# A change to a kernel

A Trainium2 kernel in raw Bass. Each change is traced through the code before it is run; then its result is given, and at the end why.

## The inputs

From the reference program:

~~~python
kernel_name = 'mk_decoder_preln_d1_seqx_r4_8e9115'
~~~

The reference program's inputs, by name, type and shape:

~~~text
x: float32 [2, 1024, 256]
ctx_1024: float32 [2, 77, 256]
L0_attn_Wc_down: float32 [256, 128]
L0_attn_Wq_up: float32 [128, 256]
L0_attn_Wkv_up: float32 [128, 32]
L0_attn_Wc_proj: float32 [256, 256]
L0_xattn_W_qkv: float32 [256, 768]
L0_xattn_b_qkv: float32 [768]
L0_xattn_W_out: float32 [256, 256]
L0_xattn_b_out: float32 [256]
L0_ffn_gate_w: float32 [14, 256]
L0_ffn_w1: float32 [14, 256, 512]
L0_ffn_b1: float32 [14, 512]
L0_ffn_w2: float32 [14, 512, 256]
L0_ffn_b2: float32 [14, 256]
~~~

## The kernel

This version passes the check below. Parts that the changes do not touch are left out, as marked.

~~~python
from contextlib import ExitStack
import concourse.bass as bass
from concourse import mybir
ALU = mybir.AluOpType
ACT = mybir.ActivationFunctionType
BF16 = mybir.dt.bfloat16
F16 = mybir.dt.float16
U32 = mybir.dt.uint32
I32 = mybir.dt.int32
F32 = mybir.dt.float32
AX_X = mybir.AxisListType.X
P = 128
EPS = 1e-5
# ... lines 14 to 20 stand in the diff
    S = ctx_in.shape[1]
    E, _, F = w1.shape
    HD = w_kvup.shape[1] // 2
    H = D // HD
    LAT = w_down.shape[1]
    C = D // P
    FC = F // P
    NT = T // P
    N = B * NT
    KQ = SPLIT * HD
    KM = KQ + 3
# ... lines 32 to 47 stand in the diff
    assert T * B <= 2048
    with ExitStack() as stack:
        def sb(name, shape, dt=F32):
            return stack.enter_context(nc.sbuf_tensor(name, shape, dt))
        def sem(name):
            return stack.enter_context(nc.semaphore(name))
        ps = stack.enter_context(nc.psum_tensor("ps", [P, 8, 512], F32))
        def bank(k):
            return ps[:, k, :]
        X = sb("X", [P, N, D])
        WORDS = E * 2 * WPE
        BIGBUF = sb("BIGBUF", [P, WORDS])
        taken = [0]
        def place(shape, dt=F32, src=None):
# ... lines 62 to 85 stand in the diff
        bkv = place([2 * D])[0:1]
        wqkvup = place([D + 2 * HD])
        wproj = place([C, D])
        KVF = place([4, 2 * HD])
# ... lines 90 to 97 stand in the diff
        ARENA = sb("ARENA", [P, E * D])
# ... lines 99 to 101 left out
        STG = sb("STG", [P, 2 * WPE])
# ... lines 103 to 114 stand in the diff
        bqrow = place([D], src=XN3)[0:1]
        assert taken[0] <= 3 * 4 * D
        taken[0] = 3 * 4 * D
        V2X = place([B, H, 32], src=XN3)[0:S]
        raw_at = 2 * 512
        qupraw = STG[:, raw_at:raw_at + D]
        wqraw = STG[:, raw_at + D:raw_at + (1 + C) * D].rearrange("p (c n) -> p c n", c=C)
        bqraw = STG[0:1, raw_at + (1 + C) * D:raw_at + (2 + C) * D]
        def by_dim(columns):
            return columns.rearrange("p (h d) -> p d h", h=H)
        def turned(columns):
            return columns.rearrange("p (d h) -> p d h", h=H)
        bqc = sb("bqc", [P, C])
        wout = sb("wout", [P, C, D])
        bout = sb("bout", [P, D])
        gateT = sb("gateT", [P, C, E])
# ... lines 131 to 136 stand in the diff
        onesb = sb("onesb", [P, P], BF16)
        ones1 = sb("ones1", [1, P])
# ... lines 139 to 150 stand in the diff
        scratch_act = sb("scratch_act", [P, 2])
# ... lines 152 to 173 left out
        tiles = sb("tiles", [P, E])
# ... lines 175 to 179 left out
        taken[0] = 0
        place_of = place([N, E], src=XT)
        levels = place([E, LEVELS], src=XT)
        taken[0] = N * E
# ... lines 184 to 187 left out
        index = sb("index", [P, NX], U32)
# ... lines 189 to 207 left out
        YS = XN[:, 4:6, :]
        HF = XT[:, 0, :].rearrange("p (a f) -> p a f", a=2)
        H16 = [piece.bitcast(F16).rearrange("p (h f) -> p h f", h=2)
# ... lines 211 to 217 stand in the diff
        filled, rows_ready = sem("filled"), sem("rows_ready")
        consts, w_loaded, s_small, ctx_loaded = sem("consts"), sem("w_loaded"), sem("small_loaded"), sem("ctx_loaded")
        x_loaded = [sem("x_loaded_%d" % c) for c in range(NC)]
# ... lines 221 to 227 stand in the diff
        ct_ready, kv2_ready, kx2_ready, kt2_ready = sem("ct_ready"), sem("kv2_ready"), sem("kx2_ready"), sem("kt2_ready")
        bias_added = sem("bias_added")
        nm_ready, mp_ready, mt_ready = sem("nm_ready"), sem("mp_ready"), sem("mt_ready")
        mrows = [sem("mrows_%d" % a) for a in range(4)]
        st_full, p_ready, pv_done = sem("st_full"), sem("p_ready"), sem("pv_done")
# ... lines 233 to 240 stand in the diff
        GROUPS = N // 2
        BY_POOL = GROUPS - 2
        b2_loaded, x3_stored = sem("b2_loaded"), sem("x3_stored")
        ranked, slot_ready, te_ready = sem("ranked"), sem("slot_ready"), sem("te_ready")
        inverse_ready, inverted, index_ready = sem("inverse_ready"), sem("inverted"), sem("index_ready")
        xg_loaded = [sem("xg_loaded_even"), sem("xg_loaded_odd")]
        e = {k: sem("e_" + k) for k in """xg_transposed xh_ready xl_ready up_done act_ready hh_ready hl_ready down_done
            y_half y_ready""".split()}
# ... lines 249 to 254 left out
        preps = [(kind, c) for kind in "SX" for c in range(NC)]
        prep_at = {p: m for m, p in enumerate(preps)}
        self_preps = [m for m, (kind, _) in enumerate(preps) if kind == "S"]
        number = {item: n for n, item in enumerate(items)}
        def where(n):
            kind, t = items[n]
            return kind, t, t // NT, t % NT, t // 4, (t % 4) * P
# ... lines 262 to 275 stand in the diff
            return 2 if kind == "S" and t % NT >= 4 else 1
# ... lines 277 to 295 stand in the diff
                lead, turn = (5.0, 3.4) if items[n][0] == "S" else (3.6, 2.3)
                cur = min(cur, begin[n] - lead)
                put += [(cur + 0.01, ("mp", n, 0)), (begin[n] - turn, ("mt", n, 0))]
# ... lines 299 to 331 left out
            z = done[number[("S", N - 1)]]
            put.append((z + 10.3, ("rc", 0, 0)))
            for k, (at, high) in enumerate(ROUND_AT):
# ... lines 335 to 341 stand in the diff
                    (end + 5.3, ("low", E - 3, 1)), (end + 6.0, ("low", E - 2, 0)), (end + 6.1, ("low", E - 2, 1))]
            put.sort(key=lambda o: o[0])
            out, moved, home, before, users, at = [], set(), {}, {}, [None] * RING_BANKS, 0
            for _, o in put:
                if o in moved:
                    continue
                if o[0] in RING_KINDS + TAIL_KINDS:
                    width = max_tiles(o[1])[o[2]][5] if o[0] == "max" else 1
                    if at + width > RING_BANKS:
                        at = 0
# ... lines 352 to 357 left out
                    at = (at + width) % RING_BANKS
# ... lines 359 to 366 left out
        order, ring_home, ring_before = schedule()
# ... lines 368 to 371 left out
        def ring_free(o):
            if o[0] in TAIL_KINDS:
                return {"ytr": yn_ready, "yt": yt_ready, "proj": x1_ready}[o[0]], o[1] + 1
            if o[0] == "mt":
# ... lines 376 to 382 stand in the diff
        event_at, seen = {}, {}
        for kind, n, k in order:
            if kind == "ln1":
                event_at[("L", preps[n][1])] = len(event_at)
            elif kind == "stat":
                what, t = items[n]
# ... lines 389 to 394 left out
        def last_stat(n):
            what, t = items[n]
            return n == max(number[(what, 4 * (t // 4) + i)] for i in range(4))
        unit_at, quad_at = {}, {}
# ... lines 399 to 406 left out
        def _(sp):
# ... lines 408 to 412 left out
            for b in range(B):
                sp.dma_start(CX[:, b, :], ctx_in[b]).then_inc(ctx_loaded, 16)
            for q in credited:
                sp.sem_inc(q, CREDIT)
            for kind, n, k in order:
# ... lines 418 to 443 stand in the diff
                                 w1[slot_].rearrange("(c p) f -> p c f", p=P)).then_inc(raw_loaded[a], 16)
                    sp.dma_start(STAGES[a][:, WPE:2 * WPE].rearrange("p (c f) -> p c f", c=FC),
                                 w2[slot_].rearrange("(c p) f -> p c f", p=P)).then_inc(raw_loaded[a], 16)
            sp.wait_ge(inverted, 1)
# ... lines 448 to 465 left out
        def _(pool):
            chain = [0]
            def link(ins):
                chain[0] += 1
                ins.then_inc(pool_chain, 1)
                pool.wait_ge(pool_chain, chain[0])
# ... lines 472 to 477 stand in the diff
            link(nc.gpsimd.affine_select(out=mask_ts[:], in_=mask_ts[:], compare_op=ALU.is_ge, fill=BIG, base=0,
                                         pattern=[[-1, P]], channel_multiplier=1))
            link(nc.gpsimd.memset(mask_st[:], 0.0))
# ... lines 481 to 488 stand in the diff
            nc.gpsimd.memset(V2X[:, :, :, HV:32], 0.0).then_inc(filled, 1)
            def router_constants():
# ... lines 491 to 501 left out
                                        pattern=[[1, E], [-1, E]], channel_multiplier=0)
# ... lines 503 to 530 stand in the diff
                        ins = nc.gpsimd.tensor_tensor(X[:, t, :], X[:, t, :], bout[:], ALU.add)
# ... lines 532 to 536 left out
                elif kind == "mp":
# ... lines 538 to 552 stand in the diff
                pool.wait_ge(e["y_ready"], CREDIT + j + 1)
# ... lines 554 to 571 left out
        def _(act):
# ... lines 573 to 580 left out
            act.dma_start(wqkv[:, :, D:3 * D], w_qkv.rearrange("(c p) n -> p c n", p=P)[:, :, D:3 * D]).then_inc(s_small, 16)
            act.dma_start(bkv, b_qkv[D:3 * D].rearrange("(a n) -> a n", a=1)).then_inc(s_small, 16)
            act.dma_start(bqraw, b_qkv[0:D].rearrange("(a n) -> a n", a=1)).then_inc(s_small, 16)
            act.dma_start(wout[:], w_out.rearrange("(c p) n -> p c n", p=P)).then_inc(s_small, 16)
            act.dma_start(bout[:], b_out.partition_broadcast(P)).then_inc(s_small, 16)
# ... lines 586 to 592 stand in the diff
                kind, n, k = o
                if kind == "xt":
# ... lines 595 to 607 left out
                elif kind == "q":
# ... lines 609 to 615 left out
                    else:
                        nc.scalar.copy(SPL[:, n % 2, 0, k, :], slot_of(o)).then_inc(h_ready, 1)
                elif kind == "kt":
                    full(o)
                    c = preps[n][1]
# ... lines 621 to 630 stand in the diff
                    used = B * C * S
                    nc.scalar.copy(CT[:], flat[:, 0:used].rearrange("p (b c s) -> p b c s", b=B, c=C)).then_inc(ct_ready, 1)
                    nc.scalar.copy(gateT[:], flat[:, used:used + C * E].rearrange("p (c e) -> p c e", c=C)).then_inc(ct_ready, 1)
                    nc.scalar.copy(b1T[:], flat[:, used + C * E:used + (C + FC) * E].rearrange("p (c e) -> p c e", c=FC)).then_inc(ct_ready, 1)
                    used += (C + FC) * E
# ... lines 636 to 660 stand in the diff
                        act.wait_ge(yf_turned, n - 1)
                    nc.scalar.copy(YF[:, n % 2, :], bank(PV_BANK)).then_inc(yf_ready, 1)
# ... lines 663 to 671 left out
                elif kind == "xd":
                    act.wait_ge(x3_ready, 4 * n + 4)
                    act.dma_start(XD.rearrange("(p n) d -> p n d", n=N)[:, 4 * n:4 * n + 4, :],
                                  XN3[:, 4 * n:4 * n + 4, :]).then_inc(x3_stored, 16)
                elif kind == "ex":
                    act.wait_ge(lg_ready, n + 1)
                    nc.scalar.activation(ex[:, 4 * n:4 * n + 4, :], lg[:, 4 * n:4 * n + 4, :], ACT.Exp).then_inc(ex_ready, 1)
                elif kind == "high":
# ... lines 680 to 696 stand in the diff
                                               ACT.Copy, scale=UP)
                    ins.then_inc(raw_high[a], 1)
            nc.scalar.activation(scratch_act[:, 0:1], ones_act[:], ACT.Gelu)
            def turn(u, c):
# ... lines 701 to 703 left out
                nc.scalar.activation(X16[:, c % 2, 0, :, :], bank(c % 2)[:, 0:D].rearrange("p (c t) -> p c t", c=C), ACT.Copy,
                                     scale=UP).then_inc(e["xh_ready"], 1)
# ... lines 706 to 733 left out
        def _(dve):
            chain = [0]
            def link(ins):
                chain[0] += 1
                ins.then_inc(dve_chain, 1)
                dve.wait_ge(dve_chain, chain[0])
# ... lines 740 to 780 left out
            for o in order:
# ... lines 782 to 789 left out
                elif kind == "xn":
                    what, c = preps[n]
                    dve.wait_ge(rstd_ready, power_at[event_of(n)] + 1)
                    if n >= 2:
                        dve.wait_ge(ring_full, full_at[("xt", n - 2, 1)])
                    for i in range(4):
                        t = 4 * c + i
                        nc.vector.tensor_scalar(XN[:, 4 * (n % 2) + i, :], X[:, t, :], mv3[:, t, 0:1], rstd3[:, t:t + 1],
                                                ALU.subtract, ALU.mult).then_inc(xn_ready, 1)
# ... lines 799 to 813 stand in the diff
                    dve.wait_ge(filled, 1)
                    if a >= 2:
                        dve.wait_ge(ring_full, full_at[("kt", self_preps[a - 2], 0)])
                    nc.vector.tensor_copy(KVF[:], slot_of(("kv", n, 0))[:, 0:4 * 2 * HD].rearrange("p (n d) -> p n d", n=4)).then_inc(kv_ready, 1)
# ... lines 818 to 831 stand in the diff
                    if k == 0 and n >= 4:
# ... lines 833 to 840 stand in the diff
                    if last and two:
                        dve.wait_ge(smax_free, nth(o))
                        nc.vector.tensor_tensor(nm[:, n % 4, :], nmx[:, n % 4, 0, :], nmx[:, n % 4, 1, :],
# ... lines 844 to 855 left out
                elif kind == "add":
                    what, t, b, i, c, col = where(n)
# ... lines 858 to 921 left out
            QUARTER = 2 * N // 4
# ... lines 923 to 1005 left out
        def _(pe):
# ... lines 1007 to 1010 left out
            for o in order:
# ... lines 1012 to 1050 left out
                elif kind == "kv":
                    for i in range(4):
                        ins = mm(slot_of(o)[:, i * 2 * HD:(i + 1) * 2 * HD], LT[:, i * P:(i + 1) * P], wqkvup[:, D:D + 2 * HD],
                                 start=i == 0, stop=i == 3, skip_group_check=True)
                    ins.then_inc(ring_full, 1)
                elif kind == "kt":
# ... lines 1057 to 1063 stand in the diff
                    pe.wait_ge(rows_ready, 2)
                    pe.wait_ge(s_small, 16 * 9)
                    flat = slot_of(o)
# ... lines 1067 to 1078 left out
                elif kind == "kv2":
                    pe.wait_ge(ct_ready, 4)
                    mm(slot_of(o)[0:S, :], ones1[0:1, 0:S], bkv, start=True, stop=False)
                    for c in range(C):
                        ins = mm(slot_of(o)[0:S, :], CT[:, n, c, :], wqkv[:, c, D:3 * D], start=False, stop=c == C - 1)
# ... lines 1084 to 1135 stand in the diff
                    pe.wait_ge(p_ready, q + 4)
                    if k == 0 and n >= 1:
# ... lines 1138 to 1150 stand in the diff
                    home = slot_of(o)
# ... lines 1152 to 1161 left out
                elif kind == "proj":
                    what = items[n][0]
# ... lines 1164 to 1223 left out
            def give(u, c, ex_, ahead=None):
# ... lines 1225 to 1235 left out
                        locate_first(ahead, f)
# ... lines 1237 to 1243 stand in the diff
            for f in range(FC):
# ... lines 1245 to 1280 left out
~~~

## The check

Each version is built for the chip and then run in the instruction-level simulator with its race detector on. The run must end, and the outputs must be finite and agree with the reference within bounds. A version can fail by a data race, a semaphore race, a deadlock, NaN or inf, wrong values, a read of memory that it has not written, or a refusal by the build. The simulator fills memory that was never written with NaN and refuses most reads of bytes that still belong to an earlier tile. The race detector takes semaphore waits and drains, with what follows from them, as order. Queue order serves between TensorE's matmuls and transposes, except in the row-tile case below; on another engine it does not order a compute instruction's write after an earlier compute instruction's read, whatever the distance. It also counts as data races, when nothing orders them, two engines on one PSUM bank and 32-partition quadrant, reads included; two matmuls from different row tiles of one tiling mode into one bank and quadrant; and two Pool instructions in which different Q7 cores both read or both write the same 16 partitions, the cores being counted from each operand's start partition. A wait on an engine's compute instruction covers its earlier compute instructions. Most reads of SBUF or PSUM bytes last written under another tensor's name are refused, padding included.

## Change 1, to the kernel above

~~~diff
--- before.py
+++ after.py
@@ -14,7 +14,8 @@
 CREDIT = 1
 BIG = -1.0e30
 UP = 64.0
-SPLIT = 6
+SPLIT = 3
+HALF = 64
 def decoder_layer(nc, x, ctx_in, w_down, w_qup, w_kvup, w_proj, w_qkv, b_qkv, w_out, b_out,
                   gate_w, w1, b1, w2, b2, out):
     B, T, D = x.shape
@@ -32,16 +33,17 @@
     HV = HD + 1
     HG = 4
     G = H // HG
-    SCALE = float(HD) ** -0.5
+    SCALE = float(HD) ** -0.5 / (UP * UP)
+    HH = H // 2
     SP = 80
     NX = (2 * T * B + E * (P - 1)) // P
     NX += (3 - NX) % 6
     LEVELS = T * B // P
     WPE = C * F
     assert LAT == P and WPE == FC * D and KQ <= 96 and HG * P == 512 and S <= SP
-    ROUNDS = ((8, 0), (11, 0), (10, 1), (0, 0), (1, 1), (12, 0), (13, 1), (2, 0), (3, 1), (4, 0), (5, 1), (6, 0), (7, 1), (9, 2))
-    ROUND_AT = ((0.3, 3.0), (4.7, 7.4), (6.7, 9.3), (9.0, 11.5), (11.0, 13.5), (13.2, 15.7), (15.2, 17.6), (17.3, 19.8),
-                (19.3, 21.8), (21.4, 24.3), (23.4, 26.2))
+    ROUNDS = ((4, 0), (5, 1), (13, 0), (8, 1), (9, 0), (11, 1), (10, 2), (12, 0), (0, 1), (1, 2), (2, 0), (3, 1), (6, 3), (7, 2))
+    ROUND_AT = ((-40.0, -35.0), (-32.0, -27.0), (-24.0, -19.0), (-8.0, 3.0), (-6.0, 5.4), (5.2, 8.4), (7.0, 10.6), (9.0, 13.0),
+                (11.4, 15.0), (13.4, 18.0), (16.0, 25.0))
     assert len(ROUNDS) == E
     CHUNK = 4 * P
     NC = N // 4
@@ -62,24 +64,25 @@
             count = 1
             for k in shape:
                 count *= k
-            words = count // 2 if dt == BF16 else count
+            words = count // 2 if dt in (BF16, F16) else count
             flat = BIGBUF[:] if src is None else src[:].rearrange("p n d -> p (n d)")
             piece = flat[:, taken[0]:taken[0] + words]
             taken[0] += words
             assert taken[0] <= flat.shape[1]
-            if dt == BF16:
-                piece = piece.bitcast(BF16)
+            if dt in (BF16, F16):
+                piece = piece.bitcast(dt)
             axes = "abcde"[:len(shape)]
             if len(shape) == 1:
                 return piece
             return piece.rearrange("p (%s) -> p %s" % (" ".join(axes), " ".join(axes)), **dict(zip(axes, shape)))
-        QT = place([NC, H, CHUNK], BF16)
-        KX = place([2, 4, KQ + 16], BF16)
-        KX2 = place([B, H, KQ + 16], BF16)[0:S]
-        KT = place([B, T], BF16)
+        QT = place([NC, HH, CHUNK], F16)
+        assert taken[0] == NC * 2 * WPE
+        taken[0] = 8 * 2 * WPE
+        KX = place([2, 4, 2 * HALF], F16)
+        KX2 = place([B, HH, 2 * HALF], F16)[0:S]
+        KT = place([B, T], F16)
         LT = place([CHUNK])
         wdown = place([C, LAT])
-        krest = place([4, HD])
         assert taken[0] <= 10 * 2 * WPE
         taken[0] = 10 * 2 * WPE
         wqkv = place([C, 3 * D])
@@ -90,8 +93,7 @@
         KV2 = place([B, 2 * D])[0:S]
         assert taken[0] <= 12 * 2 * WPE
         taken[0] = (E - 2) * 2 * WPE
-        SPL = place([2, 3, 2, CHUNK], BF16)
-        RR = place([2, CHUNK])
+        SPL = place([2, 2, 2, CHUNK], F16)
         W16 = BIGBUF[:].bitcast(F16).rearrange("p (e m h x) -> p e m h x", e=E, m=2, h=2)
         XN = sb("XN", [P, NT, D])
         XT = sb("XT", [P, C, T])
@@ -103,12 +105,11 @@
         RING = 8
         PRING = [PR[:, a, u, :] for a in range(3) for u in range(2)] + [STG[:, u * 512:(u + 1) * 512] for u in range(2)]
         YF = STG[:, 2 * 512:4 * 512].rearrange("p (a t) -> p a t", a=2)
-        STAGES = [BIGBUF[:, 9 * 2 * WPE:10 * 2 * WPE], XN[:].rearrange("p n d -> p (n d)"), STG[:]]
+        STAGES = [BIGBUF[:, 7 * 2 * WPE:8 * 2 * WPE], BIGBUF[:, 6 * 2 * WPE:7 * 2 * WPE], XN[:].rearrange("p n d -> p (n d)"), STG[:]]
         XN3 = sb("XN3", [P, N, D])
         taken[0] = 0
         CX = place([B, D], src=XN3)[0:S]
         CT = place([B, C, S], src=XN3)
-        krest2 = place([H, HD], src=XN3)[0:S]
         gaterow = place([D], src=XN3)[0:E]
         b1row = place([F], src=XN3)[0:E]
         VX = place([N, 32], src=XN3)
@@ -131,6 +132,7 @@
         b1T = sb("b1T", [P, FC, E])
         ident = sb("ident", [P, P])
         identb = sb("identb", [P, P], BF16)
+        identh = sb("identh", [P, P], F16)
         mask_ts = sb("mask_ts", [P, P], BF16)
         mask_st = sb("mask_st", [P, P], BF16)
         before = sb("before", [P, P], BF16)
@@ -139,12 +141,12 @@
         halfneg = sb("halfneg", [P, N])
         KTBUF = sb("KTBUF", [P, 1, B * H * SP // 2])
         taken[0] = 0
-        KT2 = place([B, H, SP], BF16, src=KTBUF)
+        KT2 = place([B, HH, SP], F16, src=KTBUF)
         nmx = sb("nmx", [P, 4, 2, H])
         nm = sb("nm", [P, 4, H])
         mrest = sb("mrest", [P, H])
-        MP = sb("MP", [P, 4, 3, H], BF16)
-        MT = sb("MT", [3 * H, 4, P], BF16)
+        MP = sb("MP", [P, 4, 2, 3, HH], F16)
+        MT = sb("MT", [3 * H, 4, P], F16)
         rinv = sb("rinv", [P, 2, H])
         YT = sb("YT", [P, 2, C, P])
         scratch = sb("scratch", [P, 1])
@@ -211,7 +213,7 @@
                for piece in (XT[:, 1, 0:F], XT[:, 1, F:2 * F], KTBUF[:, 0, 0:F])]
         RET = BIGBUF[:, 0:2 * N * D].rearrange("p (k n d) -> p k n d", k=2, n=N)
         FINAL = BIGBUF[:, 2 * N * D:3 * N * D].rearrange("p (n d) -> p n d", n=N)
-        QS = nc.dram_tensor("query_parts", (2 * NC, 3, D, CHUNK), BF16, kind="Internal").ap()
+        QS = nc.dram_tensor("query_parts", (2 * NC, 2, D, CHUNK), F16, kind="Internal").ap()
         XD = nc.dram_tensor("by_token", (N * P, D), F32, kind="Internal").ap()
         BACK = 2 * N * P
         YD = nc.dram_tensor("by_choice", (BACK + NX * P, D), F32, kind="Internal").ap()
@@ -221,7 +223,7 @@
         dve_chain, pool_chain = sem("dve_chain"), sem("pool_chain")
         ring_full, smax_free = sem("ring_full"), sem("smax_free")
         var_ready, rstd_ready, xn_ready, xt_ready = sem("var_ready"), sem("rstd_ready"), sem("xn_ready"), sem("xt_ready")
-        lt_ready, h_ready, r_ready, split_ready = sem("lt_ready"), sem("h_ready"), sem("r_ready"), sem("split_ready")
+        lt_ready, h_ready, split_ready = sem("lt_ready"), sem("h_ready"), sem("split_ready")
         qs_written = [sem("qs_written_even"), sem("qs_written_odd")]
         qt_loaded = [sem("qt_loaded_%d" % m) for m in range(2 * NC)]
         kv_ready, kx_ready, kt_ready = sem("kv_ready"), sem("kx_ready"), sem("kt_ready")
@@ -233,8 +235,8 @@
         yf_ready, yf_turned = sem("yf_ready"), sem("yf_turned")
         yn_ready, yn_transposed, yt_ready = sem("yn_ready"), sem("yn_transposed"), sem("yt_ready")
         proj_done, x1_ready = sem("proj_done"), sem("x1_ready")
-        raw_loaded = [sem("raw_loaded_%d" % a) for a in range(3)]
-        raw_high, raw_low = [sem("raw_high_%d" % a) for a in range(3)], [sem("raw_low_%d" % a) for a in range(3)]
+        raw_loaded = [sem("raw_loaded_%d" % a) for a in range(4)]
+        raw_high, raw_low = [sem("raw_high_%d" % a) for a in range(4)], [sem("raw_low_%d" % a) for a in range(4)]
         stored = sem("stored")
         x3_ready, xt3_ready, lg_ready, ex_ready, hot_ready = (sem("x3_ready"), sem("xt3_ready"), sem("lg_ready"), sem("ex_ready"),
                                                               sem("hot_ready"))
@@ -262,14 +264,14 @@
         def max_tiles(n):
             kind, t = items[n]
             if kind == "X":
-                return [(0, 6, 0, S, 0, 2), (12, 4, 0, S, 0, 1)]
+                return [(0, 6, 0, S, 0, 2), (6, 2, 0, S, 0, 2)]
             keys = (t % NT + 1) * P
             head = min(keys, 512)
             hb = 512 // head
-            tiles = [(h, hb, 0, head, 0, 2) for h in range(0, H, 2 * hb)]
+            tiles = [(h, hb, 0, head, 0, 2) for h in range(0, HH, hb)]
             if keys > 512:
                 hb = 512 // (keys - 512)
-                tiles += [(h, hb, 512, keys - 512, 1, 2) for h in range(0, H, 2 * hb)]
+                tiles += [(h, hb, 512, keys - 512, 1, 2) for h in range(0, HH, hb)]
             return tiles
         def chunks(n):
             kind, t = items[n]
@@ -277,19 +279,20 @@
         def quads(n):
             kind, t = items[n]
             return t % NT + 1 if kind == "S" else 1
-        USES = [sum(1 for _, other in ROUNDS if other == a) for a in range(3)]
+        USES = [sum(1 for _, other in ROUNDS if other == a) for a in range(4)]
         def use(n):
             return sum(1 for _, a in ROUNDS[:n] if a == ROUNDS[n][1])
         RING_KINDS = ("max", "mt", "xt", "lt", "q", "kv", "kt", "cx", "kv2", "k2t", "rx", "rl")
         TAIL_KINDS = ("ytr", "yt", "proj")
         RING_AT, RING_BANKS = 3, 4
         PV_BANK = 7
+        PLACE_OF = (0, 2, 1, 3)
         RATE = 2.4
         def schedule():
             flat = [(n, p) for n in range(2 * N) for p in range(2 * quads(n))]
             begin = {n: q for q, (n, p) in enumerate(flat) if p == 0}
             done = {n: q + 1 for q, (n, p) in enumerate(flat)}
-            put = [(q + 0.25 + 0.5 * u, ("st", n, 2 * p + u)) for q, (n, p) in enumerate(flat) for u in range(2)]
+            put = [(q + 0.5, ("st", n, p)) for q, (n, p) in enumerate(flat)]
             put += [(q + 1.95, ("pv", n, p // 2)) for q, (n, p) in enumerate(flat) if p % 2 == 1]
             need, cur = {}, len(flat)
             for n in reversed(range(2 * N)):
@@ -335,7 +338,7 @@
                 put += [(z + d, (what, k, h)) for d, what, h in
                         ((at, "load", 0), (high, "high", 0), (high + 0.5, "high", 1), (high + 1, "low", 0), (high + 1.5, "low", 1))]
             end = done[number[("X", N - 1)]]
-            put += [(z + 26.0, ("load", E - 3, 0)), (z + 27.8, ("load", E - 2, 0)), (end + 3.0, ("load", E - 1, 0)),
+            put += [(z + 18.0, ("load", E - 3, 0)), (end + 3.0, ("load", E - 2, 0)), (z + 22.0, ("load", E - 1, 0)),
                     (end + 0.5, ("high", E - 3, 0)), (end + 1.6, ("high", E - 3, 1)), (end + 2.2, ("high", E - 2, 0)),
                     (end + 3.1, ("high", E - 2, 1)), (end + 7.6, ("high", E - 1, 0)), (end + 7.7, ("high", E - 1, 1)),
                     (end + 1.0, ("rs", 0, 0)), (end + 1.5, ("low", E - 3, 0)), (end + 2.6, ("rs", 0, 1)),
@@ -376,7 +379,7 @@
                 return mt_ready, o[1] + 1
             if o[0] == "cx":
                 return ct_ready, 4
-            return {"max": smax_free, "xt": xt_ready, "lt": lt_ready, "q": r_ready, "kv": kv_ready, "kt": kt_ready,
+            return {"max": smax_free, "xt": xt_ready, "lt": lt_ready, "q": split_ready, "kv": kv_ready, "kt": kt_ready,
                     "kv2": kv2_ready, "k2t": kt2_ready, "rx": xt3_ready, "rl": lg_ready}[o[0]], nth(o)
         def slot_of(o):
             return bank(ring_home[o])
@@ -418,26 +421,28 @@
                 if kind == "mt":
                     what, t, b, i, c, col = where(n)
                     sp.wait_ge(mt_ready, n + 1)
-                    sp.dma_start(QT[KQ:KQ + 3, c, :, col:col + P], MT[:, n % 4, :]).then_inc(mrows[n % 4], 16)
+                    for u in range(2):
+                        sp.dma_start(QT[HALF * u + KQ:HALF * u + KM, c, :, col:col + P],
+                                     MT[3 * HH * u:3 * HH * (u + 1), n % 4, :]).then_inc(mrows[n % 4], 16)
                 elif kind == "qw":
                     sp.wait_ge(split_ready, 2 * n + k + 1)
                     sp.dma_start(QS[n][:, k * P:(k + 1) * P, :].rearrange("r p t -> p r t"),
                                  SPL[:, n % 2, :, k, :]).then_inc(qs_written[n % 2], 16)
                 elif kind == "rd":
                     sp.wait_ge(qs_written[n % 2], 32 * (n // 2 + 1))
-                    parts = QS[n].rearrange("r (d h) t -> (r d) (h t)", d=HD)
-                    for row, count in ((0, 3), (3, 2), (5, 1)):
-                        sp.dma_start(QT[row * HD:(row + count) * HD, preps[n][1], :, :].rearrange("p h t -> p (h t)"),
-                                     parts[0:count * HD, :]).then_inc(qt_loaded[n], 16)
+                    parts = QS[n].rearrange("r (d u h) t -> (r d) u (h t)", d=HD, u=2)
+                    for u in range(2):
+                        for row, count in ((0, 1), (1, 2)):
+                            at = HALF * u + row * HD
+                            sp.dma_start(QT[at:at + count * HD, preps[n][1], :, :].rearrange("p h t -> p (h t)"),
+                                         parts[0:count * HD, u, :]).then_inc(qt_loaded[n], 16)
                 elif kind == "load":
                     slot_, a = ROUNDS[n]
                     if use(n) > 0:
                         sp.wait_ge(raw_low[a], use(n))
-                    elif a == 0:
-                        sp.wait_ge(st_full, unit_at[(number[("S", N - 1)], 4 * quads(N - 1) - 1)] + 1)
-                    elif a == 1:
+                    elif a == 2:
                         sp.wait_ge(ring_full, full_at[("xt", 2 * NC - 1, 1)])
-                    else:
+                    elif a == 3:
                         sp.wait_ge(pv_done, len(quad_at))
                         sp.wait_ge(yf_turned, 2 * N)
                     sp.dma_start(STAGES[a][:, 0:WPE].rearrange("p (c f) -> p c f", c=C),
@@ -472,6 +477,7 @@
             link(nc.gpsimd.memset(ident[:], 0.0))
             link(nc.gpsimd.affine_select(out=ident[:], in_=ident[:], compare_op=ALU.not_equal, fill=1.0, base=0,
                                          pattern=[[-1, P]], channel_multiplier=1))
+            nc.gpsimd.tensor_copy(identh[:], ident[:])
             link(nc.gpsimd.tensor_copy(identb[:], ident[:]))
             nc.gpsimd.memset(halfneg[:], -0.5)
             link(nc.gpsimd.memset(mask_ts[:], 0.0))
@@ -481,8 +487,10 @@
             link(nc.gpsimd.affine_select(out=mask_st[:], in_=mask_st[:], compare_op=ALU.is_ge, fill=BIG, base=0,
                                          pattern=[[1, P]], channel_multiplier=-1))
             nc.gpsimd.memset(ones1[:], 1.0).then_inc(consts, 1)
-            nc.gpsimd.memset(KX[:, :, :, KQ:KM], 1.0)
-            nc.gpsimd.memset(KX2[:, :, :, KQ:KM], 1.0)
+            for u in range(2):
+                for key in (KX, KX2):
+                    nc.gpsimd.memset(key[:, :, :, HALF * u + KQ:HALF * u + KM], UP * UP)
+                    nc.gpsimd.memset(key[:, :, :, HALF * u + KM:HALF * (u + 1)], 0.0)
             nc.gpsimd.memset(VX[:, :, HD:HV], 1.0)
             nc.gpsimd.memset(VX[:, :, HV:32], 0.0)
             nc.gpsimd.memset(V2X[:, :, :, HD:HV], 1.0)
@@ -503,28 +511,21 @@
                 nc.gpsimd.tensor_copy(iotaf[:], iotai[:]).then_inc(consts, 1)
             def context_parts(b):
                 pool.wait_ge(kv2_ready, b + 1)
-                k = KV2[:, b, 0:D].rearrange("p (h d) -> p h d", h=H)
-                part = [KX2[:, b, :, q * HD:(q + 1) * HD] for q in range(SPLIT)]
-                for q in (1, 2):
-                    nc.gpsimd.tensor_copy(part[q], k)
-                link(nc.gpsimd.tensor_copy(part[0], k))
-                link(nc.gpsimd.tensor_tensor(krest2[:], k, part[0], ALU.subtract))
-                nc.gpsimd.tensor_copy(part[4], krest2[:])
-                link(nc.gpsimd.tensor_copy(part[3], krest2[:]))
+                k = KV2[:, b, 0:D].rearrange("p (u h d) -> p u h d", u=2, h=HH)
+                part = [KX2[:, b].rearrange("p h (u r d) -> p r u h d", u=2, d=HD)[:, q] for q in range(SPLIT)]
+                for u in range(2):
+                    nc.gpsimd.tensor_copy(part[2][:, u], k[:, u])
+                    link(nc.gpsimd.tensor_copy(part[0][:, u], k[:, u]))
                 nc.gpsimd.tensor_copy(V2X[:, b, :, 0:HD], KV2[:, b, D:2 * D].rearrange("p (h d) -> p h d", h=H))
-                nc.gpsimd.tensor_tensor(part[5], krest2[:], part[3], ALU.subtract).then_inc(kx2_ready, 1)
+                for u in range(2):
+                    ins = nc.gpsimd.tensor_tensor(part[1][:, u], k[:, u], part[0][:, u], ALU.subtract)
+                ins.then_inc(kx2_ready, 1)
             for kind, n, k in order:
                 if kind == "pow":
                     event = event_of(n)
                     row = slice(4 * event[1], 4 * event[1] + 4)
                     pool.wait_ge(var_ready, event_at[event] + 1)
                     nc.gpsimd.tensor_tensor(rstd3[:, row], ve3[:, row], halfneg[:, 0:4], ALU.pow).then_inc(rstd_ready, 1)
-                elif kind == "qr":
-                    q = 2 * n + k
-                    pool.wait_ge(r_ready, q + 1)
-                    link(nc.gpsimd.tensor_copy(SPL[:, n % 2, 1, k, :], RR[:, q % 2, :]))
-                    nc.gpsimd.tensor_tensor(SPL[:, n % 2, 2, k, :], RR[:, q % 2, :], SPL[:, n % 2, 1, k, :],
-                                            ALU.subtract).then_inc(split_ready, 1)
                 elif kind == "bias":
                     pool.wait_ge(xn_ready, 4 * (n + 1))
                     for t in range(4 * preps[n][1], 4 * preps[n][1] + 4):
@@ -538,15 +539,16 @@
                     pool.wait_ge(nm_ready, n + 1)
                     if n >= 4:
                         pool.wait_ge(mt_ready, n - 3)
-                    m = nm[:, n % 4, :]
-                    link(nc.gpsimd.tensor_copy(MP[:, n % 4, 0, :], m))
-                    link(nc.gpsimd.tensor_tensor(mrest[:], m, MP[:, n % 4, 0, :], ALU.subtract))
-                    link(nc.gpsimd.tensor_copy(MP[:, n % 4, 1, :], mrest[:]))
-                    nc.gpsimd.tensor_tensor(MP[:, n % 4, 2, :], mrest[:], MP[:, n % 4, 1, :],
+                    m = mrest[:].rearrange("p (u h) -> p u h", u=2)
+                    link(nc.gpsimd.tensor_scalar(mrest[:], nm[:, n % 4, :], 1.0 / (UP * UP), None, ALU.mult))
+                    link(nc.gpsimd.tensor_copy(MP[:, n % 4, :, 0, :], m))
+                    link(nc.gpsimd.tensor_tensor(m, m, MP[:, n % 4, :, 0, :], ALU.subtract))
+                    link(nc.gpsimd.tensor_copy(MP[:, n % 4, :, 1, :], m))
+                    nc.gpsimd.tensor_tensor(MP[:, n % 4, :, 2, :], m, MP[:, n % 4, :, 1, :],
                                             ALU.subtract).then_inc(mp_ready, 1)
             pool.wait_ge(index_ready, 1)
             pool.wait_ge(x3_stored, 16 * 4)
-            for a in range(3):
+            for a in range(4):
                 pool.wait_ge(raw_low[a], USES[a])
             AFTER = 5
             def scatter(j):
@@ -586,7 +588,7 @@
             act.dma_start(gaterow[:], gate_w).then_inc(s_small, 16)
             act.dma_start(b1row[:], b1).then_inc(s_small, 16)
             act.wait_ge(w_loaded, 48)
-            nc.scalar.copy(turned(wqkvup[:, 0:D]), by_dim(qupraw)).then_inc(rows_ready, 1)
+            nc.scalar.activation(turned(wqkvup[:, 0:D]), by_dim(qupraw), ACT.Copy, scale=UP).then_inc(rows_ready, 1)
             def full(o):
                 act.wait_ge(ring_full, full_at[o])
             for o in order:
@@ -621,10 +623,10 @@
                     if n == self_preps[0]:
                         act.wait_ge(s_small, 16 * 9)
                         for k in range(C):
-                            nc.scalar.copy(turned(wqkv[:, k, 0:D]), by_dim(wqraw[:, k, :]))
-                        nc.scalar.copy(turned(bqrow), by_dim(bqraw)).then_inc(rows_ready, 1)
-                    nc.scalar.copy(KT[0:KM, c // 2, (c % 2) * CHUNK:(c % 2 + 1) * CHUNK],
-                                   slot_of(o).bitcast(BF16)[0:KM, 0:CHUNK]).then_inc(kt_ready, 1)
+                            nc.scalar.activation(turned(wqkv[:, k, 0:D]), by_dim(wqraw[:, k, :]), ACT.Copy, scale=UP)
+                        nc.scalar.activation(turned(bqrow), by_dim(bqraw), ACT.Copy, scale=UP).then_inc(rows_ready, 1)
+                    nc.scalar.copy(KT[:, c // 2, (c % 2) * CHUNK:(c % 2 + 1) * CHUNK],
+                                   slot_of(o).bitcast(F16)[:, 0:CHUNK]).then_inc(kt_ready, 1)
                 elif kind == "cx":
                     full(o)
                     flat = slot_of(o)
@@ -636,25 +638,27 @@
                     nc.scalar.copy(bqc[:], flat[:, used:used + C]).then_inc(ct_ready, 1)
                 elif kind == "kv2":
                     full(o)
-                    nc.scalar.copy(KV2[:, n, :], slot_of(o)[0:S, :]).then_inc(kv2_ready, 1)
+                    nc.scalar.activation(KV2[:, n, 0:D], slot_of(o)[0:S, 0:D], ACT.Copy, scale=UP)
+                    nc.scalar.copy(KV2[:, n, D:2 * D], slot_of(o)[0:S, D:2 * D]).then_inc(kv2_ready, 1)
                 elif kind == "k2t":
                     full(o)
-                    nc.scalar.copy(KT2[0:KM, n, 8 * k:8 * k + 8, 0:S],
-                                   slot_of(o).bitcast(BF16)[0:KM, 0:8 * SP].rearrange("p (h s) -> p h s", s=SP)[:, :, 0:S]
+                    nc.scalar.copy(KT2[:, n, 4 * k:4 * k + 4, 0:S],
+                                   slot_of(o).bitcast(F16)[:, 0:4 * SP].rearrange("p (h s) -> p h s", s=SP)[:, :, 0:S]
                                    ).then_inc(kt2_ready, 1)
                 elif kind == "mt":
                     full(o)
                     if n >= 4:
-                        act.wait_ge(mrows[n % 4], 16 * (n // 4))
-                    nc.scalar.copy(MT[:, n % 4, :], slot_of(o).bitcast(BF16)[0:3 * H, 0:P]).then_inc(mt_ready, 1)
+                        act.wait_ge(mrows[n % 4], 32 * (n // 4))
+                    nc.scalar.copy(MT[:, n % 4, :], slot_of(o).bitcast(F16)[0:3 * H, 0:P]).then_inc(mt_ready, 1)
                 elif kind == "st":
-                    q = unit_at[(n, k)]
                     rows = P if items[n][0] == "S" else S
-                    act.wait_ge(st_full, q + 1)
-                    if q >= RING:
-                        act.wait_ge(pv_done, (q - RING) // 4 + 1)
-                    nc.scalar.activation(PRING[q % RING][0:rows], bank(q % RING_AT)[0:rows], ACT.Exp,
-                                         scale=SCALE).then_inc(p_ready, 1)
+                    for u in range(2):
+                        q = unit_at[(n, 2 * k + u)]
+                        act.wait_ge(st_full, q + 1)
+                        if q >= RING:
+                            act.wait_ge(pv_done, (q - RING) // 4 + 1)
+                        nc.scalar.activation(PRING[q % RING][0:rows], bank(q % RING_AT)[0:rows], ACT.Exp,
+                                             scale=SCALE).then_inc(p_ready, 1)
                 elif kind == "yf":
                     act.wait_ge(pv_done, quad_at[(n, quads(n) - 1)] + 1)
                     if n >= 2:
@@ -680,17 +684,19 @@
                     slot_, a = ROUNDS[n]
                     act.wait_ge(raw_loaded[a], 32 * (use(n) + 1))
                     if k == 0:
-                        if slot_ < 8:
-                            act.wait_ge(st_full, unit_at[(number[("X", 4 * (slot_ // 2) + 3)], 3)] + 1)
-                        elif slot_ == 8:
+                        if slot_ < NC:
+                            act.wait_ge(st_full, unit_at[(number[("X", 4 * slot_ + 3)], 3)] + 1)
+                        elif slot_ == 6:
+                            act.wait_ge(raw_low[1], USES[1])
+                        elif slot_ == 7:
+                            act.wait_ge(raw_low[0], USES[0])
+                        elif slot_ in (8, 9):
                             act.wait_ge(st_full, unit_at[(number[("S", N - 1)], 4 * quads(N - 1) - 1)] + 1)
-                        elif slot_ == 9:
-                            act.wait_ge(raw_low[0], USES[0])
                         elif slot_ == 10:
                             act.wait_ge(ring_full, full_at[("q", 2 * NC - 1, 1)])
                         elif slot_ == 11:
                             act.wait_ge(x1_ready, N)
-                        else:
+                        elif slot_ == 12:
                             act.wait_ge(qs_written[0], 32 * NC)
                             act.wait_ge(qs_written[1], 32 * NC)
                     ins = nc.scalar.activation(W16[:, slot_, k, 0, :], STAGES[a].rearrange("p (m x) -> p m x", m=2)[:, k, :],
@@ -799,15 +805,13 @@
                 elif kind == "qr":
                     q = 2 * n + k
                     dve.wait_ge(h_ready, q + 1)
-                    if q >= 2:
-                        dve.wait_ge(split_ready, q - 1)
                     if preps[n][0] == "X":
-                        nc.vector.scalar_tensor_tensor(out=RR[:, q % 2, :], in0=slot_of(("q", n, k)), scalar=bqc[:, k:k + 1],
+                        nc.vector.scalar_tensor_tensor(out=SPL[:, n % 2, 1, k, :], in0=slot_of(("q", n, k)), scalar=bqc[:, k:k + 1],
                                                        in1=SPL[:, n % 2, 0, k, :], op0=ALU.add,
-                                                       op1=ALU.subtract).then_inc(r_ready, 1)
+                                                       op1=ALU.subtract).then_inc(split_ready, 1)
                     else:
-                        nc.vector.tensor_tensor(RR[:, q % 2, :], slot_of(("q", n, k)), SPL[:, n % 2, 0, k, :],
-                                                ALU.subtract).then_inc(r_ready, 1)
+                        nc.vector.tensor_tensor(SPL[:, n % 2, 1, k, :], slot_of(("q", n, k)), SPL[:, n % 2, 0, k, :],
+                                                ALU.subtract).then_inc(split_ready, 1)
                 elif kind == "kx":
                     a, c = self_preps.index(n), preps[n][1]
                     full(("kv", n, 0))
@@ -818,14 +822,13 @@
                     dve.wait_ge(kv_ready, a + 1)
                     key = KVF[:, :, 0:HD]
                     kx = KX[:, a % 2]
-                    def parts(lo, hi):
-                        return kx[:, :, lo * HD:hi * HD].rearrange("p n (r d) -> p n r d", r=hi - lo)
+                    high = kx.rearrange("p n (m x) -> p n m x", x=2 * HD)[:, :, :, 0:HD]
+                    halves = kx.rearrange("p n (u x) -> p n u x", u=2)
                     nc.vector.tensor_copy(VX[:, 4 * c:4 * c + 4, 0:HD], KVF[:, :, HD:2 * HD])
-                    link(nc.vector.tensor_copy(parts(0, 3), key.unsqueeze(2).to_broadcast([P, 4, 3, HD])))
-                    link(nc.vector.tensor_tensor(krest[:], key, kx[:, :, 0:HD], ALU.subtract))
-                    link(nc.vector.tensor_copy(parts(3, 5), krest[:].unsqueeze(2).to_broadcast([P, 4, 2, HD])))
-                    nc.vector.tensor_tensor(kx[:, :, 5 * HD:6 * HD], krest[:], kx[:, :, 3 * HD:4 * HD],
-                                            ALU.subtract).then_inc(kx_ready, 1)
+                    link(nc.vector.tensor_scalar(high, key.unsqueeze(2).to_broadcast([P, 4, 4, HD]), UP, None, ALU.mult))
+                    nc.vector.scalar_tensor_tensor(out=halves[:, :, :, HD:2 * HD], in0=key.unsqueeze(2).to_broadcast([P, 4, 2, HD]),
+                                                   scalar=UP, in1=halves[:, :, :, 0:HD], op0=ALU.mult,
+                                                   op1=ALU.subtract).then_inc(kx_ready, 1)
                 elif kind == "max":
                     h0, nh, s0, ns, c, width = max_tiles(n)[k]
                     full(o)
@@ -833,8 +836,8 @@
                         dve.wait_ge(mp_ready, n - 3)
                     two = chunks(n) == 2
                     last = k == len(max_tiles(n)) - 1
-                    dst = nmx[:, n % 4, c, h0:h0 + width * nh] if two else nm[:, n % 4, h0:h0 + width * nh]
-                    ins = nc.vector.tensor_reduce(dst.rearrange("p (a h) -> p a h", a=width),
+                    dst = nmx[:, n % 4, c, :] if two else nm[:, n % 4, :]
+                    ins = nc.vector.tensor_reduce(dst.rearrange("p (a h) -> p a h", a=width)[:, :, h0:h0 + nh],
                                                   ps[:, ring_home[o]:ring_home[o] + width, 0:nh * ns].rearrange("p a (h s) -> p a h s", h=nh),
                                                   AX_X, ALU.max, negate=True)
                     ins.then_inc(smax_free, 1)
@@ -1057,7 +1060,7 @@
                     a = self_preps.index(n)
                     pe.wait_ge(kx_ready, a + 1)
                     for i in range(4):
-                        ins = tr(slot_of(o).bitcast(BF16)[0:KM, i * P:(i + 1) * P], KX[:, a % 2, i, 0:KM], identb[:])
+                        ins = tr(slot_of(o).bitcast(F16)[:, i * P:(i + 1) * P], KX[:, a % 2, i, :], identh[:])
                     ins.then_inc(ring_full, 1)
                 elif kind == "cx":
                     pe.wait_ge(ctx_loaded, 32)
@@ -1084,52 +1087,59 @@
                     ins.then_inc(ring_full, 1)
                 elif kind == "k2t":
                     pe.wait_ge(kx2_ready, n + 1)
-                    for h in range(8):
-                        ins = tr(slot_of(o).bitcast(BF16)[0:KM, h * SP:h * SP + S], KX2[:, n, 8 * k + h, 0:KM], identb[0:S, 0:S])
+                    for h in range(4):
+                        ins = tr(slot_of(o).bitcast(F16)[:, h * SP:h * SP + S], KX2[:, n, 4 * k + h, :], identh[0:S, 0:S])
                     ins.then_inc(ring_full, 1)
                 elif kind == "max":
                     what, t, b, i, c, col = where(n)
                     h0, nh, s0, ns, _, width = max_tiles(n)[k]
                     if k == 0:
-                        pe.wait_ge(qt_loaded[prep_at[(what, c)]], 48)
+                        pe.wait_ge(qt_loaded[prep_at[(what, c)]], 64)
                         if what == "S":
                             pe.wait_ge(kt_ready, self_preps.index(prep_at[(what, c)]) + 1)
                         else:
                             pe.wait_ge(kt2_ready, 2 * B)
                     diag = what == "S" and s0 + ns == (i + 1) * P
-                    for e_ in range(width * nh):
-                        a, h, o_ = e_ % nh, h0 + e_, bank(ring_home[o] + e_ // nh)
-                        keys = KT[0:KQ, b, s0:s0 + ns] if what == "S" else KT2[0:KQ, b, h, 0:S]
-                        ins = mm(o_[:, a * ns:(a + 1) * ns], QT[0:KQ, c, h, col:col + P], keys,
-                                 start=a == 0, stop=not diag and a == nh - 1, skip_group_check=True)
-                        if diag:
-                            ins = mm(o_[:, (a + 1) * ns - P:(a + 1) * ns], identb[:], mask_ts[:],
-                                     start=False, stop=a == nh - 1, skip_group_check=True)
+                    for a in range(nh):
+                        for u in range(2):
+                            rows, o_ = slice(HALF * u, HALF * u + KQ), bank(ring_home[o] + u)
+                            keys = KT[rows, b, s0:s0 + ns] if what == "S" else KT2[rows, b, h0 + a, 0:S]
+                            ins = mm(o_[:, a * ns:(a + 1) * ns], QT[rows, c, h0 + a, col:col + P], keys,
+                                     start=a == 0, stop=not diag and a == nh - 1, skip_group_check=True)
+                    if diag:
+                        for a in range(nh):
+                            for u in range(2):
+                                o_ = bank(ring_home[o] + u)
+                                ins = mm(o_[:, (a + 1) * ns - P:(a + 1) * ns], identb[:], mask_ts[:],
+                                         start=False, stop=a == nh - 1, skip_group_check=True)
                     ins.then_inc(ring_full, 1)
                 elif kind == "mt":
                     pe.wait_ge(mp_ready, n + 1)
-                    tr(slot_of(o).bitcast(BF16)[0:3 * H, 0:P], MP[:, n % 4, :, :].rearrange("p k h -> p (k h)"),
-                       identb[:]).then_inc(ring_full, 1)
+                    tr(slot_of(o).bitcast(F16)[0:3 * H, 0:P], MP[:, n % 4].rearrange("p u k h -> p (u k h)"),
+                       identh[:]).then_inc(ring_full, 1)
                 elif kind == "st":
                     what, t, b, i, c, col = where(n)
-                    q = unit_at[(n, k)]
+                    q = unit_at[(n, 2 * k)]
                     if k == 0:
-                        pe.wait_ge(mrows[n % 4], 16 * (n // 4 + 1))
-                    if q >= RING_AT:
-                        pe.wait_ge(p_ready, q - RING_AT + 1)
-                    o_ = bank(q % RING_AT)
-                    if what == "S":
-                        j, g = k // 4, k % 4
-                        ins = mm(o_, KT[0:KM, b, j * P:(j + 1) * P], QT[0:KM, c, g * HG:(g + 1) * HG, col:col + P],
-                                 start=True, stop=j < i)
-                        if j == i:
-                            ins = mm(o_, identb[:], mask_st[:].unsqueeze(1).to_broadcast([P, HG, P]), start=False, stop=True)
-                    else:
-                        for a in range(HG):
-                            h = k * HG + a
-                            ins = mm(o_[0:S, a * P:(a + 1) * P], KT2[0:KM, b, h, 0:S], QT[0:KM, c, h, col:col + P],
-                                     start=a == 0, stop=a == HG - 1, skip_group_check=True)
-                    ins.then_inc(st_full, 1)
+                        pe.wait_ge(mrows[n % 4], 32 * (n // 4 + 1))
+                    if q + 1 >= RING_AT:
+                        pe.wait_ge(p_ready, q + 1 - RING_AT + 1)
+                    for a in range(HG if what == "X" else 1):
+                        for u in range(2):
+                            o_, rows, h = bank((q + u) % RING_AT), slice(HALF * u, HALF * u + KM), (k % 2) * HG
+                            if what == "S":
+                                j = k // 2
+                                ins = mm(o_, KT[rows, b, j * P:(j + 1) * P], QT[rows, c, h:h + HG, col:col + P],
+                                         start=True, stop=j < i)
+                            else:
+                                ins = mm(o_[0:S, a * P:(a + 1) * P], KT2[rows, b, h + a, 0:S], QT[rows, c, h + a, col:col + P],
+                                         start=a == 0, stop=a == HG - 1, skip_group_check=True)
+                            if a == HG - 1 or (what == "S" and j < i):
+                                ins.then_inc(st_full, 1)
+                    if what == "S" and j == i:
+                        for u in range(2):
+                            mm(bank((q + u) % RING_AT), identb[:], mask_st[:].unsqueeze(1).to_broadcast([P, HG, P]), start=False,
+                               stop=True).then_inc(st_full, 1)
                 elif kind == "pv":
                     what, t, b, i, c, col = where(n)
                     q = unit_at[(n, 4 * k)]
@@ -1138,13 +1148,13 @@
                         pe.wait_ge(yf_ready, n)
                     if what == "S":
                         for g in range(G):
-                            ins = mm(bank(PV_BANK)[32 * g:32 * g + 32, :], VX[:, b * NT + k, :], PRING[(q + g) % RING],
+                            ins = mm(bank(PV_BANK)[32 * g:32 * g + 32, :], VX[:, b * NT + k, :], PRING[(q + PLACE_OF[g]) % RING],
                                      start=k == 0, stop=k == i)
                     else:
                         for a in range(HG):
                             for g in range(G):
                                 ins = mm(bank(PV_BANK)[32 * g:32 * g + 32, a * P:(a + 1) * P], V2X[:, b, g * HG + a, :],
-                                         PRING[(q + g) % RING][0:S, a * P:(a + 1) * P], start=a == 0, stop=a == HG - 1,
+                                         PRING[(q + PLACE_OF[g]) % RING][0:S, a * P:(a + 1) * P], start=a == 0, stop=a == HG - 1,
                                          skip_group_check=True)
                     ins.then_inc(pv_done, 1)
                 elif kind == "ytr":
@@ -1237,7 +1247,7 @@
                 ins.then_inc(e["down_done"], 1)
             turn(0, 0)
             turn(0, 1)
-            for a in range(3):
+            for a in range(4):
                 pe.wait_ge(raw_low[a], USES[a])
             pe.wait_ge(te_ready, 1)
             of = experts(0)
~~~

### Trace

1. Diff by hunk.
- Constants: SPLIT 6 to 3, HALF 64, SCALE divided by 4096, HH, new ROUNDS and ROUND_AT.
- Placement: QT, KX, KX2, KT, SPL, KT2, MP, MT, QS become F16. krest, krest2 and RR go. STAGES grows to four, and identh is added.
- Semaphores: r_ready goes; raw_loaded, raw_high and raw_low get four entries; mrows counts 32 per item.
- Schedule: max_tiles in pairs of banks, one "st" op per pair of units, PLACE_OF, and the last loads moved.
- SP: two MT DMAs, four query DMAs, load waits by stage.
- Pool: identh, constants 4096 and 0, context_parts, mp. "qr" goes.
- ACT: scaling by UP, F16 copies, paired "st", new waits in "high".
- DVE: qr writes SPL, kx in two instructions, max destination.
- PE: transposes through identh, row tiles at 0 and 64, four raw_low waits.

2. Space. The shapes fit D=256, H=16, HD=16, T=1024, B=2, F=512, so 2*WPE=2048 words. QT is 4*8*512/2 = 8192 words, equal to NC*2*WPE. From word 16384: KX 512, KX2 1024, KT 1024, LT 512, wdown 256, total 3328, within 4096. SPL is 2048 words and fills slot 12. Slots 4, 5, 6, 7 and 13 have no printed early tenant, so raw_loaded alone is enough for slots 4, 5 and 13. Stages 0 and 1 are slots 7 and 6.

3. Query and key parts. QS view "(d u h)" gives head u*8+h. The DMAs place [high, high, low] at rows 0, 16, 32 of each half. `high` writes KX columns 0-15, 32-47, 64-79, 96-111, and the low part goes to 16-31 and 80-95. The products are hh, hl, lh. Columns 48-50 hold 4096 and 51-63 hold 0, written by Pool before `filled`, on which DVE waits. All 128 columns are written before the transpose. The `link` on the high write orders the subtraction that reads it.

4. Context keys. 128 = 2*4*16, so r=4, and parts 0..2 with the memset r=3 fill it. KV2 keys carry UP and values do not. kx2_ready sits on the last tensor_tensor. KT2 receives 4 head pairs for each k=0,1, and 2*B=4 increments match the wait.

5. Is the removed r_ready wait needed? DVE now writes SPL itself after h_ready q+1. PE frees the bank on split_ready, after DVE's read. RR no longer exists. Slot 12 waits for both qs_written at 32*NC. Closed.

6. Row max rows. MP order (u k h) gives 24 rows per u, and MT[24u:24u+24] fills three rows of eight heads. Two DMAs add 32; PE waits 32*(n//4+1), and ACT waits 32*(n//4) before reuse. The stored value is nm/4096 and the key constant is 4096, so psum holds 4096*(score-max), which SCALE undoes. Sound.

7. Row tiles in "st". At q=0 the banks are 0 (rows 0-50) and 1 (rows 64-114). At q=2 they are 2 and 0, and bank 0 now comes from the other row tile. `pe.wait_ge(p_ready, q + 1 - RING_AT + 1)` gives 1, so ACT has finished unit 0. At q=4 the banks are 1 and 2 and the wait is 3, covering units 1 and 2. Within a pair the tiles use different banks. The mask matmul has K=128, another tiling mode. Every unit gets one st_full. "max" likewise separates u by bank. Closed.

8. Head order. Unit 2*(k%2)+u holds group 2u+(k%2): units 0,1,2,3 hold groups 0,2,1,3. PLACE_OF = (0,2,1,3) inverts this. How unit_at is filled stands in omitted lines; the new key (n, 2k+u) needs every unit entered there, which cannot be checked.

9. Stage counts. Stage 0 serves slots 4,13,9,12,2 (5); stage 1 serves 5,8,11,0,3 (5); stage 2 serves 10,1,7 (3); stage 3 serves 6 (1). Middle trips: the round 7 load at z+9.0 needs raw_low[0] at 3, and round 4's low is at z+6.9. The round 9 load at z+13.4 needs round 6's low at z+12.1. Round 10 (slot 2) high at z+25 waits for X item 11, whose last "st" is at z+23.5. These run forward in schedule order.

10. The last rounds. Round 11 is (3,1), round 12 is (6,3), round 13 is (7,2). With E=14, `("high", E - 2, 0)` stays at end+2.2. It waits for raw_loaded[3], whose load is now at end+3.0, after all pv_done and `yf_turned` 2*N. It also waits `elif slot_ == 6: act.wait_ge(raw_low[1], USES[1])`, which is 5. Which op gives the fifth? Stage 1's fifth round is round 11, whose second half is `(end + 5.3, ("low", E - 3, 1))`. So ACT stops at its end+2.2 position for an op at position end+5.3 on another engine.

11. Can that op run while ACT stands still? Its own input, high(11,1) at end+1.6, is earlier on ACT. It must, however, follow everything earlier on its engine. The printed Pool branches do not hold "low", which points to DVE. The last pv stands at (end-1)+1.95 = end+0.95. After it come yf, ytr (the turning), normalisation, yt, proj, add, then the router for the last chunk. ACT carries yf, ex and, in omitted lines, probably copies of that chain. DVE carries the normalisation, add and router steps.

12. If any DVE op placed before end+5.3 needs an ACT op placed after end+2.2, there is a cycle: ACT waits for low(11,1), DVE waits for ACT. A chain starting at end+0.95 with about seven engine hand-overs hardly finishes its ACT part by end+2.2, and DVE's low half was held back to end+5.3, behind that chain. The exact times stand in omitted lines. In the earlier version round 12 was (7,1), loaded at z+27.8 and waiting only for an X st_full, so position end+2.2 was harmless. The slot that must wait for a stage's last use, 9, was round 13, high at end+7.6, after low(11,1).

13. Is the other swap harmful? Round 13 (7,2) loads at z+22 with raw_low[2] at 2, from round 9 at z+19.5, and its high at end+7.6 waits for raw_low[0] at 5 from round 10. That closes.

14. Weighing. Numerics, row tiles, layout and stage counts hold where printed. The one serious fault is round 12: ACT blocks in order at end+2.2 for a low conversion at end+5.3 on an engine that most likely needs ACT's tail work first. The forecast is a deadlock. What remains for a pass is that DVE's ops up to end+5.3 need nothing from ACT after end+2.2.

Verdict before the run: it deadlocks (chance of passing: 33 in 100).

### Result

The version was refused by the build.

~~~text
AssertionError: scalar_tensor_tensor: in0 lowers to [[28672, 128], [32, 4], [0, 2], [1, 16]], which has 3 free dimensions of more than one element; the compiler back end takes at most two besides the partition dimension (contiguous dimensions merge: slice or rearrange the operand so that they do, or issue one scalar_tensor_tensor per outer index) (the compiler back end: "ScalarTensorTensor instruction requires 2D or 3D inputs")
  line 1287, in kernel: decoder_layer(nc, *args)
  line 739, in decoder_layer: @block.vector
  line 829, in _: nc.vector.scalar_tensor_tensor(out=halves[:, :, :, HD:2 * HD], in0=key.unsqueeze(2).to_broadcast([P, 4, 2, HD]),
~~~

## Trying a fix

The build refuses the `scalar_tensor_tensor` of the `kx` branch. Its `in0`, `key.unsqueeze(2).to_broadcast([P, 4, 2, HD])`, has `[28672, 128]` for the partitions of `BIGBUF`, then `[32, 4]` over the four tiles of `KVF`, `[0, 2]` over the halves and `[1, 16]` over `HD`. A zero step merges with neither neighbour, so three free dimensions remain where two are allowed. The output and `in1`, with steps 128, 64 and 1, have as many. Change 1 brought this line in. A repair that keeps `scalar_tensor_tensor` and the waits on `kx_ready` must write both low parts with at most two free dimensions and signal `kx_ready` once, after the second. One instruction per half does that and keeps the arithmetic. The other printed `scalar_tensor_tensor`, in `qr`, has one free dimension, and the `tensor_scalar` before the refused line was accepted.

~~~diff
--- before.py
+++ after.py
@@ -827,7 +827,8 @@
                     nc.vector.tensor_copy(VX[:, 4 * c:4 * c + 4, 0:HD], KVF[:, :, HD:2 * HD])
                     link(nc.vector.tensor_scalar(high, key.unsqueeze(2).to_broadcast([P, 4, 4, HD]), UP, None, ALU.mult))
-                    nc.vector.scalar_tensor_tensor(out=halves[:, :, :, HD:2 * HD], in0=key.unsqueeze(2).to_broadcast([P, 4, 2, HD]),
-                                                   scalar=UP, in1=halves[:, :, :, 0:HD], op0=ALU.mult,
-                                                   op1=ALU.subtract).then_inc(kx_ready, 1)
+                    for u in range(2):
+                        ins = nc.vector.scalar_tensor_tensor(out=halves[:, :, u, HD:2 * HD], in0=key, scalar=UP,
+                                                             in1=halves[:, :, u, 0:HD], op0=ALU.mult, op1=ALU.subtract)
+                    ins.then_inc(kx_ready, 1)
                 elif kind == "max":
                     h0, nh, s0, ns, c, width = max_tiles(n)[k]
~~~

Each operand now has two free dimensions, four tiles by sixteen columns. Both instructions stand after the `link` on the high parts and write disjoint columns. The single `kx_ready` increment on the second covers the first, so the counts on TensorE stay. No space is added. The remaining risk is a fault the refusal hid: the wait of round 12 on `raw_low[1]`, named in step 10, rests on left-out lines and could still deadlock. That risk is considerable but unproved. Chance of passing: 62 in 100.

The patched version failed with a data race.

~~~text
RaceCondition: Single-core race (core 0)
WRITE(mrest) without proper synchronization with prior op READ(mrest) which is Pool instruction #34, but this WRITE is only synchronized with Pool instructions through #33.
Prior Instruction I-357 :  PL TensorTensor wait:S[pool_chain]>=11 out=[dt.float16@MP_set+16:[[192, 128], [24, 2], [1, 8]]] in=[dt.float32@mrest_set:[[16, 128], [1, 16]], dt.float16@MP_set+8:[[192, 128], [24, 2], [1, 8]]] op=AluOpType.subtract  update:S[mp_ready]++1
Current Instruction I-359 :  PL TensorScalarPtr wait:S[nm_ready]>=2 out=[dt.float32@mrest_set:[[16, 128], [1, 16]]] in=[dt.float32@nm_set+16:[[64, 128], [1, 16]], 0.000244140625] op0=AluOpType.mult reverse0=False op1=AluOpType.bypass reverse1=False apply_transpose=False is_tensor_scalar_addr=False is_scalar_tensor_tensor=False is_tensor_tensor_scan=False negate_second_output=False  update:S[pool_chain]++1
~~~

### A second try, on top of the first

The refusal is gone; a race it hid now shows. Pool instruction #34, I-357, reads `mrest` as it writes the third part of `MP`. I-359, the next item's `tensor_scalar`, overwrites `mrest` with order only through #33. Change 1 made `mrest` the first write of an item; before, a linked copy into `MP` preceded it and covered that read. A wait for `mp_ready` at `n` supplies the missing order. The slip also stands in `kx`: the last instruction now reads `KVF` without a link, and the next `tensor_copy` into `KVF` waits at most for the transpose two items back. A wait for `kx_ready` at `a` closes it. Step 10's wait of round 12 for `low` of round 11, at `end + 5.3`, likely deadlocks, so that round's `high` moves behind it.

~~~diff
--- before.py
+++ after.py
@@ -340,6 +340,6 @@
             end = done[number[("X", N - 1)]]
             put += [(z + 18.0, ("load", E - 3, 0)), (end + 3.0, ("load", E - 2, 0)), (z + 22.0, ("load", E - 1, 0)),
-                    (end + 0.5, ("high", E - 3, 0)), (end + 1.6, ("high", E - 3, 1)), (end + 2.2, ("high", E - 2, 0)),
-                    (end + 3.1, ("high", E - 2, 1)), (end + 7.6, ("high", E - 1, 0)), (end + 7.7, ("high", E - 1, 1)),
+                    (end + 0.5, ("high", E - 3, 0)), (end + 1.6, ("high", E - 3, 1)), (end + 5.4, ("high", E - 2, 0)),
+                    (end + 5.5, ("high", E - 2, 1)), (end + 7.6, ("high", E - 1, 0)), (end + 7.7, ("high", E - 1, 1)),
                     (end + 1.0, ("rs", 0, 0)), (end + 1.5, ("low", E - 3, 0)), (end + 2.6, ("rs", 0, 1)),
                     (end + 5.3, ("low", E - 3, 1)), (end + 6.0, ("low", E - 2, 0)), (end + 6.1, ("low", E - 2, 1))]
@@ -540,4 +540,6 @@
                     if n >= 4:
                         pool.wait_ge(mt_ready, n - 3)
+                    if n >= 1:
+                        pool.wait_ge(mp_ready, n)
                     m = mrest[:].rearrange("p (u h) -> p u h", u=2)
                     link(nc.gpsimd.tensor_scalar(mrest[:], nm[:, n % 4, :], 1.0 / (UP * UP), None, ALU.mult))
@@ -819,4 +821,6 @@
                     if a >= 2:
                         dve.wait_ge(ring_full, full_at[("kt", self_preps[a - 2], 0)])
+                    if a >= 1:
+                        dve.wait_ge(kx_ready, a)
                     nc.vector.tensor_copy(KVF[:], slot_of(("kv", n, 0))[:, 0:4 * 2 * HD].rearrange("p (n d) -> p n d", n=4)).then_inc(kv_ready, 1)
                     dve.wait_ge(kv_ready, a + 1)
~~~

Both new waits ask for increments that the same engine attached to earlier instructions, so neither can block for ever, and later increments follow the wait. Each orders the overwrite after the last read. With `high` of round 12 at `end + 5.4`, its wait points backwards in the schedule and its `low` at `end + 6.0` still follows. Slots and stage counts stay. Faults in parts the run has not reached, the row tiles above all, remain possible. Chance of passing: 62 in 100.

The patched version passed the check.

The simulator accepts the patched version, not run on a chip, so the split and the `mp_ready` wait cure the two reported faults. Neither the `kx_ready` wait nor the later `high` was tested alone. The later `high` rests on left-out lines, since the need for it was never shown. "Waits at most for the transpose two items back" omits `full(("kv", n, 0))`, which may already order `KVF`. "Have as many" is false: `out` and `in1` merge to [64, 8], [1, 16].

## Why change 1 failed

By the message, `scalar_tensor_tensor` takes at most two free dimensions of more than one element, after contiguous ones merge. The removed code kept its middle broadcasts in `tensor_copy`.

The second rule is the check's: queue order on Pool does not order a write after an earlier read, so reusing `mrest` needs a wait that covers its last reader. Before the change, the linked copy of `nm` into `MP` gave that order.

On a chip. The build refuses this version, so no program exists and nothing reaches a chip.

The trace in hindsight. Step 3 missed the refusal, though what it says of the columns and the `link` holds. It treated this pair as a question of which columns are written and of the `link` between the instructions, and never wrote the operands as step and count pairs. The removed code used `tensor_copy` and `tensor_tensor`; `scalar_tensor_tensor` with a middle broadcast was new here, and its shape [P, 4, 2, HD] was printed.

Step 6 checked the values, the rows and the counts of `MP` and `MT`, and closed with "Sound". It did not ask what orders the first write of `mrest` in one item after the last read in the item before.

Steps 10 to 12 forecast a deadlock from `elif slot_ == 6: act.wait_ge(raw_low[1], USES[1])`. The wait placement is read correctly: the high of (6, 3) stood at end+2.2, the last low of stage 1 at end+5.3. The build stopped before the order could be tried, the next run ended in the race on `mrest`, and the patched version moved the high to end+5.4. Whether the old order would have locked is not shown. Step 14's "The one serious fault is round 12" is false: the refused `scalar_tensor_tensor` and the race on `mrest` were both in the printed code.

To carry over. When a change replaces simple elementwise instructions by a `scalar_tensor_tensor` over broadcast or strided views, write each operand as step and count pairs, merge contiguous ones, and check that at most two free dimensions of more than one element remain. When it moves or removes a linked instruction ahead of the write of a reused scratch tensor, find the wait that covers the last read of that tensor in the item before.
